# A change to a kernel

A Trainium2 kernel in raw Bass. Each change is traced through the code before it is run; then its result is given, and at the end why.

## The inputs

The reference program's inputs, by name, type and shape:

~~~text
L0_attn_resid_pre: float32 [4, 1024, 256]
L0_attn_W_Q: float32 [16, 256, 128]
L0_attn_W_K: float32 [16, 256, 128]
L0_attn_W_V: float32 [16, 256, 128]
L0_attn_W_O: float32 [16, 128, 256]
L0_attn_b_Q: float32 [16, 128]
L0_attn_b_K: float32 [16, 128]
L0_attn_b_V: float32 [16, 128]
L0_attn_b_O: float32 [256]
L0_ffn_wq_gate: int32 [704, 256]
L0_ffn_s_gate: float32 [704]
L0_ffn_wq_up: int32 [704, 256]
L0_ffn_s_up: float32 [704]
L0_ffn_wq_down: int32 [256, 704]
L0_ffn_s_down: float32 [256]
~~~

## The kernel

This version passes the check below. Parts that the changes do not touch are left out, as marked.

~~~python
from contextlib import ExitStack
import concourse.bass as bass
from concourse import mybir
ALU = mybir.AluOpType
ACT = mybir.ActivationFunctionType
AX_X = mybir.AxisListType.X
F32 = mybir.dt.float32
F32R = mybir.dt.float32r
BF16 = mybir.dt.bfloat16
I32 = mybir.dt.int32
P = 128
BATCH, SEQ, DM = 4, 1024, 256
HEADS, DH = 16, 128
HID = 704
TILES = SEQ // P
KD = DM // P
PAIRS = HEADS // 2
ITER_HEADS = 4
ITERS = HEADS // ITER_HEADS
SLOTS = ITER_HEADS * TILES
HALF = SEQ // 2
HT = -(-HID // P)
HT_AT = [min(P * t, HID - P) for t in range(HT)]
EPS_LN = 1e-5
EPS_ATTN = 1e-6
ZERO_POINT = 128.0
# ... lines 27 to 44 stand in the diff
def tile_chunks(tile):
    blocks = tile % TILES + 1
    at = chunks_until(tile) - CHUNKS[tile % TILES]
    return [(at + c, 4 * c, min(4, blocks - 4 * c)) for c in range(CHUNKS[tile % TILES])]
def pj_at(slot, last):
    if slot < 0 or slot % TILES >= 4 or (last and slot >= SLOTS - TILES):
        return None
    head = slot // TILES + 1
    return 4 * head + slot % TILES, head, slot % TILES
def vp_at(slot, last):
    if slot < 0 or slot % TILES not in (4, 6) or (last and slot >= SLOTS // 2):
        return None
    head = slot // TILES
# ... lines 58 to 66 stand in the diff
        def ps(name, shape, dt=F32):
            return ctx.enter_context(nc.psum_tensor(name, shape, dt))
        def sem(name):
            return ctx.enter_context(nc.semaphore(name))
# ... lines 71 to 74 left out
        wqkv = sb("wqkv", [P, 2, 2, KD, 3, 2 * DH], F32R)
        wo = sb("wo", [P, 2, 2, 2, DM], F32R)
        v_sb = sb("v_sb", [P, 2, 2, TILES, 2 * DH], F32R)
        qk = sb("qk", [P, 2, 2, 2, SEQ], F32R)
        wt = sb("wt", [P, 2, 2, TILES, 2 * P], F32R)
# ... lines 80 to 85 stand in the diff
        bias_sb = sb("bias_sb", [P, 2, BIAS_W])
        bo_sb = sb("bo_sb", [P, DM])
        sdn_sb = sb("sdn_sb", [P, DM])
        sgu_sb = sb("sgu_sb", [P, 2, HT])
# ... lines 90 to 95 left out
        rinv = sb("rinv", [P, 2 * TILES])
        stats = sb("stats", [P, TILES, 6])
        mv = sb("mv", [P, TILES, 2])
        rstd = sb("rstd", [P, 2, TILES])
        xn = e_sb[:, :, :].rearrange("p a n -> p (a n)")[:, 0:TILES * DM].rearrange("p (t d) -> p t d", d=DM)
        v_flat = v_sb[:, :, :, :, :].rearrange("p a b t n -> p a (b t n)")
        qk_flat = qk[:, :, :, :, :].rearrange("p a b c n -> p a (b c n)")
# ... lines 103 to 121 stand in the diff
        ln_aggr = sem("ln_aggr")
        ln_var = sem("ln_var")
        ln_std = sem("ln_std")
        ln_rstd = sem("ln_rstd")
        xn_ready = sem("xn_ready")
# ... lines 127 to 134 stand in the diff
        cos_done = sem("cos_done")
        sin_done = sem("sin_done")
        rot_done = sem("rot_done")
        qk_hi = sem("qk_hi")
        qk_lo = sem("qk_lo")
        vp_ready = sem("vp_ready")
        vraw_ready = sem("vraw_ready")
        v_hi = sem("v_hi")
        v_lo = sem("v_lo")
# ... lines 144 to 147 left out
        negmax_ready = sem("negmax_ready")
        exp_ready = sem("exp_ready")
        w_ready = sem("w_ready")
        sum_done = sem("sum_done")
        tp_ready = sem("tp_ready")
        wt_hi = sem("wt_hi")
        wt_lo = sem("wt_lo")
        z_ready = sem("z_ready")
        z_hi = sem("z_hi")
        z_lo = sem("z_lo")
        den_ready = sem("den_ready")
        rinv_ready = sem("rinv_ready")
# ... lines 160 to 166 stand in the diff
        h_hi = sem("h_hi")
        h_lo = sem("h_lo")
        dn_ready = sem("dn_ready")
# ... lines 170 to 192 stand in the diff
        @block.sync
        def _(sp):
            for dst, src in ((id_sb[:, :], ident), (cos_t[:, :], rope_cos), (sin_t[:, :], rope_sin),
# ... lines 196 to 228 stand in the diff
                r = c % RAW_RING
                for h in range(2):
                    sp.dma_start(swp[64 * h:64 * h + 64, r, :], raw[64 - 64 * h:128 - 64 * h, r, :])\
                        .then_inc(swap_in[r], 16)
            def slot(s, it, g, last):
# ... lines 234 to 266 stand in the diff
                    sp.dma_start(out[bass.ds(b, 1), HALF * c:HALF * (c + 1), :].rearrange("a (t p) d -> p (a t) d", p=P),
# ... lines 268 to 277 stand in the diff
                for n, (a, c) in enumerate(((0, 0), (0, 1), (1, 0))):
                    last = nc.tensor.matmul(dst, stat[a], mov[c], start=start and n == 0, stop=stop and n == 2,
                                            skip_group_check=not check)
                return last
            bank_user = [None]
            def wait_bank():
                if bank_user[0]:
                    pe.wait_ge(*bank_user[0])
# ... lines 286 to 302 left out
            def scores(tile, it):
                head, i = tile // TILES, tile % TILES
# ... lines 305 to 314 left out
            def transposes(tile, it):
                i = tile % TILES
                order = [i] + list(range(i)) if i % 2 else list(range(i + 1))
                pe.wait_ge(w_ready, it * SLOTS + tile + 1)
                for n, first, count in tile_chunks(tile):
                    pe.wait_ge(wt_lo, it * ITER_CHUNKS + n + 1)
                    for j in range(count):
                        k = order[first + j]
                        last = nc.tensor.transpose(tp[:, n % TP_RING, P * j:P * (j + 1)],
                                                   e_sb[:, tile % E_RING, P * k:P * (k + 1)], id_sb[:, :])
                    last.then_inc(tp_ready, 1)
            def weigh_values(pr, it):
                head, p = pr // 4, pr % 4
# ... lines 328 to 334 stand in the diff
                                   [wt[:, pr % 2, q, s, :] for q in range(2)], s == 0, s == 2 * p + 1)
# ... lines 336 to 369 stand in the diff
                    half, k = n // KD, n % KD
                    if k == 0:
                        pe.wait_ge(xn_ready, ln * 2 + half + 1)
                    pe.wait_ge(lt_lo, ln * 4 + n + 1)
# ... lines 374 to 377 left out
            def gate_up(u, b):
                c, h = u // HT, u % HT
                pe.wait_ge(h_ready, b * 2 * HT + u + 1)
# ... lines 381 to 386 left out
            def down(u, b):
                c, h = u // HT, u % HT
                rows = slice(P * h - HT_AT[h], P)
                pe.wait_ge(h_lo, b * 2 * HT + u + 1 + GU_RING)
# ... lines 391 to 397 left out
                if h == HT - 1:
                    last.then_inc(dn_ready, 1)
            pe.wait_ge(const_in, 16 * CONSTS)
# ... lines 401 to 430 stand in the diff
                down(2 * HT - 1, b)
        @block.scalar
# ... lines 433 to 443 stand in the diff
                act.wait_ge(rot_done, n + 1)
                at = 2 * DH + 2 * (head % 2) + c % 2
                nc.scalar.activation(raw[:, c % 2, :], mb[:, :], ACT.Identity,
                                     bias=bias_sb[:, head // 2 % 2, at:at + 1]).then_inc(raw_ready, 1)
            def qk_high(n, c, ring):
                act.wait_ge(rot_done, n + 1 + RAW_RING)
                copy(qk[:, ring, c % 2, 0, HALF * (c // 2):HALF * (c // 2 + 1)], swp[:, c % 2, :]).then_inc(qk_hi, 1)
            def v_high(n, ring, unit):
                act.wait_ge(vraw_ready, n + 1)
                copy(v_sb[:, ring, 0, 2 * unit:2 * unit + 2, :], vraw[:, :, :]).then_inc(v_hi, 1)
            def signs(tile, it):
                keys = P * (tile % TILES + 1)
                act.wait_ge(score_ready, it * SLOTS + tile + 1)
                nc.scalar.activation(sg[:, tile % E_RING, 0:keys], sc[:, tile % 2, 0:keys], ACT.Sign).then_inc(sign_ready, 1)
            def exps(tile, it):
                keys = P * (tile % TILES + 1)
# ... lines 460 to 501 stand in the diff
                    if c < 4:
                        raw_out(b * 64 + c, c, 0)
# ... lines 504 to 518 stand in the diff
                    nc.scalar.activation(raw[:, u % 2, :], sc[:, u % 2, 0:512], ACT.Silu,
                                         scale=sgu_sb[:, 0, u % HT:u % HT + 1]).then_inc(silu_ready, 1)
                silu(0)
                for u in range(2 * HT):
                    if u + 1 < 2 * HT:
                        silu(u + 1)
                    act.wait_ge(h_ready, b * 2 * HT + u + 1 + GU_RING)
                    copy(h_hl[0][:, u % HT, :], swp[:, u % 2, :]).then_inc(h_hi, 1)
        @block.vector
# ... lines 528 to 543 stand in the diff
                    nc.vector.bn_stats(stats[:, t, :], src[:, t, :]).then_inc(ln_stat, 1)
                dve.wait_ge(ln_stat, ln * TILES + TILES)
                take_waits(dve)
                for t in range(TILES):
                    nc.vector.bn_aggr(mv[:, t, :], stats[:, t, :]).then_inc(ln_aggr, 1)
                dve.wait_ge(ln_aggr, ln * TILES + TILES)
                nc.vector.tensor_scalar(rstd[:, 0, :], mv[:, :, 1], EPS_LN, None, ALU.add).then_inc(ln_var, 1)
                dve.wait_ge(ln_std, ln + 1)
                nc.vector.reciprocal(rstd[:, 0, :], rstd[:, 1, :]).then_inc(ln_rstd, 1)
                dve.wait_ge(ln_rstd, ln + 1)
# ... lines 554 to 558 left out
                for n in range(2 * KD):
                    half, k = n // KD, n % KD
                    dve.wait_ge(lt_hi, ln * 4 + n + 1)
                    at = slice(HALF * half, HALF * (half + 1))
# ... lines 563 to 568 left out
            def qk_low(n, c, ring):
                dve.wait_ge(qk_hi, n + 1)
                at = slice(HALF * (c // 2), HALF * (c // 2 + 1))
                low(qk[:, ring, c % 2, 1, at], swp[:, c % 2, :], qk[:, ring, c % 2, 0, at]).then_inc(qk_lo, 1)
            def v_bias(n, ring):
                dve.wait_ge(vp_ready, n + 1)
                dve.wait_ge(v_lo, n + 1)
                for j in range(2):
                    last = nc.vector.tensor_tensor(vraw[:, j, :], mb[:, 256 * j:256 * (j + 1)], bias_sb[:, ring, 0:2 * DH], ALU.add)
                last.then_inc(vraw_ready, 1)
            def maxima(tile, it):
                i = tile % TILES
                n, keys, ring = it * SLOTS + tile, P * (i + 1), tile % E_RING
                dve.wait_ge(sign_ready, n + 1)
                diag = sg[:, ring, P * i:keys]
                nc.vector.tensor_tensor(diag, diag, mask_sb[:, :], ALU.mult).then_inc(sign_masked, 1)
                dve.wait_ge(sign_masked, n + 1)
                take_waits(dve)
                nc.vector.tensor_tensor_reduce(e_sb[:, ring, 0:keys], sc[:, tile % 2, 0:keys], sg[:, ring, 0:keys],
                                               SCORE_SCALE, 0.0, ALU.mult, ALU.max, row_max[:, i:i + 1]).then_inc(abs_ready, 1)
                dve.wait_ge(abs_ready, n + 1)
                nc.vector.tensor_scalar(neg_max[:, i:i + 1], row_max[:, i:i + 1], -1.0, None, ALU.mult).then_inc(negmax_ready, 1)
            def sums(tile, it):
                keys = P * (tile % TILES + 1)
                dve.wait_ge(w_ready, it * SLOTS + tile + 1)
                nc.vector.tensor_reduce(row_sum[:, tile % 16:tile % 16 + 1], e_sb[:, tile % E_RING, 0:keys], AX_X, ALU.add,
                                        apply_absolute_value=True).then_inc(sum_done, 1)
            def accumulate(pr, it):
                n, at = it * ITER_PAIRS + pr, 2 * pr % 16
                dve.wait_ge(sum_done, it * SLOTS + 2 * pr + 2)
                nc.vector.tensor_scalar(den[:, at:at + 2], row_sum[:, at:at + 2], EPS_ATTN, None, ALU.add).then_inc(den_ready, 1)
                dve.wait_ge(den_ready, n + 1)
                nc.vector.reciprocal(rinv[:, at:at + 2], den[:, at:at + 2]).then_inc(rinv_ready, 1)
                dve.wait_ge(rinv_ready, n + 1)
                dve.wait_ge(wo_ready, n + 1)
# ... lines 604 to 642 stand in the diff
                    last = nc.vector.tensor_tensor(acc[:, t, :], xn[:, t, :], bo_sb[:, :], ALU.add)
# ... lines 644 to 666 stand in the diff
                    nc.vector.scalar_tensor_tensor(swp[:, u % 2, :], sc[:, u % 2, 512:1024], sgu_sb[:, 1, u % HT:u % HT + 1],
                                                   raw[:, u % 2, :], ALU.mult, ALU.mult).then_inc(h_ready, 1)
                def output(c):
                    dve.wait_ge(dn_ready, b * 2 + c + 1)
                    for j in range(2):
                        n = b * 4 + 2 * c + j
                        dve.wait_ge(y_done, n + 1)
                        for k in range(2):
                            last = nc.vector.tensor_tensor(vraw[:, k, :], tp[:, j, 256 * k:256 * (k + 1)], sdn_sb[:, :], ALU.mult)
# ... lines 676 to 682 left out
                for u in range(HT + 2, 2 * HT):
                    hidden(u)
# ... lines 685 to 695 stand in the diff
                nc.gpsimd.tensor_tensor(raw[:, c % 2, :], raw[:, c % 2, :], cos_t[:, HALF * (c // 2):HALF * (c // 2 + 1)],
                                        ALU.mult).then_inc(cos_done, 1)
            def rotate_add(n, c):
                pool.wait_ge(cos_done, n + 1)
                pool.wait_ge(sin_done, n + 1)
                nc.gpsimd.tensor_tensor(swp[:, c % 2, :], swp[:, c % 2, :], raw[:, c % 2, :], ALU.add).then_inc(rot_done, 1)
            def v_low(n, ring, unit):
                pool.wait_ge(v_hi, n + 1)
                at = slice(2 * unit, 2 * unit + 2)
                nc.gpsimd.tensor_tensor(v_sb[:, ring, 1, at, :], vraw[:, :, :], v_sb[:, ring, 0, at, :].bitcast(F32),
                                        ALU.subtract).then_inc(v_lo, 1)
            def weights(tile, it):
                keys = P * (tile % TILES + 1)
                pool.wait_ge(exp_ready, it * SLOTS + tile + 1)
# ... lines 710 to 717 stand in the diff
                    rotate_cos(it * (ITER_PJ // 2) + n // 2 + 1, c)
                    rotate_add(it * ITER_PJ + n, c)
                vp = vp_at(s - 2, last)
# ... lines 721 to 738 stand in the diff
                    nc.gpsimd.tensor_tensor(h_hl[1][:, u % HT, :], swp[:, u % 2, :], h_hl[0][:, u % HT, :].bitcast(F32),
                                            ALU.subtract).then_inc(h_lo, 1)
def kernel(L0_attn_resid_pre, L0_attn_W_Q, L0_attn_W_K, L0_attn_W_V, L0_attn_W_O, L0_attn_b_Q, L0_attn_b_K, L0_attn_b_V,
# ... lines 742 to 753 left out
    w_attn = np.concatenate([qkv.reshape(PAIRS, P, QKV_W), w_o.reshape(PAIRS, P, WO_W)], axis=2)
# ... lines 755 to 763 left out
    w_gu = np.stack([gate, up], axis=1).transpose(2, 0, 1, 3).reshape(P, GU_W)
    hidden = np.concatenate([np.arange(a, a + P) for a in HT_AT])
    w_dn = np.asarray(L0_ffn_wq_down).T[hidden].reshape(HT, P, DM).transpose(1, 0, 2).reshape(P, DN_W)
# ... lines 767 to 780 left out
~~~

## The check

Each version is built for the chip and then run in the instruction-level simulator with its race detector on. The run must end, and the outputs must be finite and agree with the reference within bounds. A version can fail by a data race, a semaphore race, a deadlock, NaN or inf, wrong values, a read of memory that it has not written, or a refusal by the build. The simulator fills memory that was never written with NaN and refuses most reads of bytes that still belong to an earlier tile.

## Change 1, to the kernel above

~~~diff
--- before.py
+++ after.py
@@ -27,18 +27,23 @@
 SCORE_SCALE = float(DH) ** -0.5
 QKV_W = KD * 3 * 2 * DH
 WO_W = 2 * DM
-PAIR_W = QKV_W + WO_W
+W_CHUNK = WO_W
+W_CHUNKS = (QKV_W + WO_W) // W_CHUNK
 GU_W = KD * 2 * HID
 DN_W = HT * DM
 BIAS_W = 2 * DH + 4
+FIRST_SLOT = 5
 CHUNKS = [-(-(i + 1) // 4) for i in range(TILES)]
 CHUNKS_BEFORE = [sum(CHUNKS[:i]) for i in range(TILES)]
 HEAD_CHUNKS = sum(CHUNKS)
 ITER_CHUNKS = HEAD_CHUNKS * ITER_HEADS
 ITER_PAIRS = SLOTS // 2
 ITER_PJ = 4 * ITER_HEADS
+ITER_WS = 2 * W_CHUNKS
+LAST_SLOT = FIRST_SLOT + SLOTS - 1
 ITER_VP = 2 * ITER_HEADS
-SCORE_RING, TP_RING, Z_RING, RAW_RING, VRAW_RING, GU_RING, ACC_RING, Y_RING = 2, 2, 1, 2, 1, 2, 4, 1
+SCORE_RING, TP_RING, RAW_RING, VRAW_RING, GU_RING, ACC_RING, Y_RING = 2, 2, 2, 1, 2, 4, 1
+WS_RING, FW_RING = 2, 4
 E_RING = 4
 def chunks_until(tile):
     return (tile // TILES) * HEAD_CHUNKS + CHUNKS_BEFORE[tile % TILES] + CHUNKS[tile % TILES]
@@ -58,9 +63,6 @@
     pair, unit = head // 2 + 1, 2 * (head % 2) + (slot % TILES - 4) // 2
     return 4 * pair + unit, pair, unit
 def build(nc, x, w_attn, biases, bo, rope_cos, rope_sin, mask, w_gu, w_dn, s_gu, s_dn, ident, out):
-    w_split = nc.dram_tensor("w_split", (PAIRS, P, 2 * PAIR_W), F32, kind="Internal").ap()
-    gu_split = nc.dram_tensor("gu_split", (P, 2 * GU_W), F32, kind="Internal").ap()
-    dn_split = nc.dram_tensor("dn_split", (P, 2 * DN_W), F32, kind="Internal").ap()
     with ExitStack() as ctx:
         def sb(name, shape, dt=F32):
             return ctx.enter_context(nc.sbuf_tensor(name, shape, dt))
@@ -80,6 +82,7 @@
         zt = sb("zt", [P, 2, 2, 2 * P], F32R)
         raw = sb("raw", [P, RAW_RING, HALF])
         swp = sb("swp", [P, RAW_RING, HALF])
+        w_stage = sb("w_stage", [P, WS_RING, W_CHUNK])
         vraw = sb("vraw", [P, 2, 2 * DH])
         e_sb = sb("e_sb", [P, E_RING, SEQ])
         sg = sb("sg", [P, E_RING, SEQ], BF16)
@@ -103,19 +106,23 @@
         gu_hl = [x_[:, 0, 0:GU_W].rearrange("p (k m n) -> p k m n", k=KD, m=2) for x_ in (v_flat, qk_flat)]
         h_hl = [x_[:, 1, 0:HT * HALF].rearrange("p (h n) -> p h n", h=HT) for x_ in (qk_flat, v_flat)]
         dn_hl = [wt[:, 0, q, 1:1 + HT, :] for q in range(2)]
-        stage = [[qk_flat[:, k // 2, (k % 2) * 2048 + 1024 * q:(k % 2) * 2048 + 1024 * (q + 1)] for q in range(2)]
-                 for k in range(4)]
+        fw_stage = [e_sb[:, 2, :], e_sb[:, 3, :], raw[:, :, :].rearrange("p a n -> p (a n)"),
+                    swp[:, :, :].rearrange("p a n -> p (a n)")]
+        fw = [(w_gu[:, HID * j:HID * (j + 1)], [gu_hl[q][:, j // 2, j % 2, :] for q in range(2)]) for j in range(2 * KD)]
+        half_dn = DN_W // 2
+        fw += [(w_dn[:, half_dn * j:half_dn * (j + 1)],
+                [dn_hl[q][:, HT // 2 * j:HT // 2 * (j + 1), :].rearrange("p h n -> p (h n)") for q in range(2)])
+               for j in range(2)]
         sc = ps("sc", [P, SCORE_RING, SEQ])
         tp = ps("tp", [P, TP_RING, 512])
         zp = ps("zp", [P, 512])
         mb = ps("mb", [P, 512])
         const_in = sem("const_in")
         passed = sem("passed")
-        prep_in = [sem(f"prep_in{k}") for k in range(3)]
-        prep_int = sem("prep_int")
-        prep_hi = sem("prep_hi")
-        prep_lo = sem("prep_lo")
-        prep_out = [sem(f"prep_out{k}") for k in range(4)]
+        ws_in = [sem(f"ws_in{k}") for k in range(WS_RING)]
+        ws_hi = sem("ws_hi")
+        ws_lo = sem("ws_lo")
+        bias_in = [sem(f"bias_in{k}") for k in range(2)]
         x_in = sem("x_in")
         acc_init = sem("acc_init")
         ln_stat = sem("ln_stat")
@@ -127,8 +134,6 @@
         lt_ready = sem("lt_ready")
         lt_hi = sem("lt_hi")
         lt_lo = sem("lt_lo")
-        wqkv_in = [sem(f"wqkv_in{k}") for k in range(2)]
-        wo_in = [sem(f"wo_in{k}") for k in range(2)]
         pj_ready = sem("pj_ready")
         raw_ready = sem("raw_ready")
         swap_in = [sem(f"swap_in{k}") for k in range(RAW_RING)]
@@ -160,7 +165,9 @@
         wo_ready = sem("wo_ready")
         acc_done = sem("acc_done")
         zero_done = sem("zero_done")
-        ffw_in = [sem(f"ffw_in{k}") for k in range(3)]
+        fw_in = [sem(f"fw_in{k}") for k in range(FW_RING)]
+        fw_hi = sem("fw_hi")
+        fw_lo = sem("fw_lo")
         gu_ready = sem("gu_ready")
         silu_ready = sem("silu_ready")
         h_ready = sem("h_ready")
@@ -170,23 +177,18 @@
         y_scaled = sem("y_scaled")
         y_done = sem("y_done")
         y_out = sem("y_out")
-        HALF_W = PAIR_W // 2
-        prep = [(w_attn[m, :, j * HALF_W:(j + 1) * HALF_W], HALF_W, False,
-                 [w_split[m, :, q * PAIR_W + j * HALF_W:q * PAIR_W + (j + 1) * HALF_W] for q in range(2)])
-                for m in range(PAIRS) for j in range(2)]
-        prep += [(w_gu[:, j * HID:(j + 1) * HID], HID, True,
-                  [gu_split[:, q * GU_W + j * HID:q * GU_W + (j + 1) * HID] for q in range(2)])
-                 for j in range(2 * KD)]
-        DN_C = DN_W // 2
-        prep += [(w_dn[:, j * DN_C:(j + 1) * DN_C], DN_C, True,
-                  [dn_split[:, q * DN_W + j * DN_C:q * DN_W + (j + 1) * DN_C] for q in range(2)])
-                 for j in range(2)]
-        ints_before = [sum(c[2] for c in prep[:n + 1]) for n in range(len(prep))]
         CONSTS = 7
-        def w_pair(m):
-            row = w_split[m:m + 1, :, :] if isinstance(m, int) else w_split[bass.ds(m, 1), :, :]
-            row = row.rearrange("a p n -> (a p) n").rearrange("p (q n) -> p q n", q=2)
-            return row[:, :, 0:QKV_W], row[:, :, QKV_W:PAIR_W]
+        def w_target(ring, chunk, part):
+            if chunk == W_CHUNKS - 1:
+                return wo[:, ring, part].rearrange("p h n -> p (h n)")
+            return wqkv[:, ring, part].rearrange("p k m n -> p (k m n)")[:, W_CHUNK * chunk:W_CHUNK * (chunk + 1)]
+        def w_split_at(slot):
+            if slot < FIRST_SLOT:
+                return None
+            for chunk, at in enumerate((8, 10, 12, 20)):
+                if slot >= at and (slot - at) % (2 * TILES) == 0:
+                    return (slot - at) // (2 * TILES), chunk
+            return None
         def take_waits(eng):
             eng.sem_inc(passed, 1)
         block = ctx.enter_context(nc.Block())
@@ -196,33 +198,20 @@
                              (bo_sb[:, :], bo),
                              (sdn_sb[:, :], s_dn), (sgu_sb[:, :, :], s_gu), (mask_sb[:, :], mask)):
                 sp.dma_start(dst, src).then_inc(const_in, 16)
-            def prep_store(n):
-                sp.wait_ge(prep_lo, n + 1)
-                for q in range(2):
-                    sp.dma_start(prep[n][3][q], stage[n % 4][q][:, 0:prep[n][1]].bitcast(F32))\
-                        .then_inc(prep_out[n % 4], 16)
-            for n, (src, width, is_int, _) in enumerate(prep):
-                if n >= 3:
-                    sp.wait_ge(prep_lo, n - 2)
-                dst = e_sb[:, n % 3, 0:width]
-                sp.dma_start(dst.bitcast(I32) if is_int else dst, src).then_inc(prep_in[n % 3], 16)
-                if n >= 2:
-                    prep_store(n - 2)
-            prep_store(len(prep) - 2)
-            prep_store(len(prep) - 1)
-            for k in range(4):
-                sp.wait_ge(prep_out[k], 32 * len(range(k, len(prep), 4)))
-            def load_wqkv(m, ring):
-                sp.dma_start(wqkv[:, ring].rearrange("p q k m n -> p q (k m n)").bitcast(F32), w_pair(m)[0])\
-                    .then_inc(wqkv_in[ring], 16)
+            def load_weights(n, m, chunk, ring):
+                at, size = W_CHUNK * chunk, W_CHUNK
+                sp.wait_ge(ws_lo, n + 1)
+                src = w_attn[m:m + 1, :, at:at + size] if isinstance(m, int) else w_attn[bass.ds(m, 1), :, at:at + size]
+                take_waits(sp)
+                sp.dma_start(w_stage[:, ring, :], src.rearrange("a p n -> (a p) n")).then_inc(ws_in[ring], 16)
+            def load_biases(m, ring):
                 src = biases[m:m + 1, :, :] if isinstance(m, int) else biases[bass.ds(m, 1), :, :]
-                sp.dma_start(bias_sb[:, ring, :], src.rearrange("a p n -> (a p) n")).then_inc(wqkv_in[ring], 16)
-            def load_wo(m, ring):
-                sp.dma_start(wo[:, ring].rearrange("p q h n -> p q (h n)").bitcast(F32), w_pair(m)[1])\
-                    .then_inc(wo_in[ring], 16)
+                sp.dma_start(bias_sb[:, ring, :], src.rearrange("a p n -> (a p) n")).then_inc(bias_in[ring], 16)
+            sp.dma_start(xn, x[0, :, :].rearrange("(t p) d -> p t d", p=P)).then_inc(x_in, 16)
             for m in range(2):
-                load_wqkv(m, m)
-                load_wo(m, m)
+                load_biases(m, m)
+                for chunk in range(W_CHUNKS):
+                    load_weights(W_CHUNKS * m + chunk, m, chunk, chunk % WS_RING)
             def swap(n, c):
                 sp.wait_ge(raw_ready, n + 1)
                 sp.wait_ge(qk_lo, n + 1)
@@ -234,33 +223,35 @@
                 pj = pj_at(s - 1, last)
                 if pj:
                     swap(it * ITER_PJ + pj[0], pj[2])
-                if s % (2 * TILES) == 6 and s < SLOTS:
-                    k = s // (2 * TILES)
-                    sp.wait_ge(raw_ready, it * ITER_PJ + 4 * (2 * k + 2))
-                    take_waits(sp)
-                    load_wqkv(k if last else g * 2 + k + 2, k % 2)
-                if s % (2 * TILES) == 1 and s > 1:
-                    k = s // (2 * TILES) - 1
-                    sp.wait_ge(wo_ready, it * ITER_PAIRS + 8 * (k + 1))
-                    take_waits(sp)
-                    load_wo(k if last else g * 2 + k + 2, k % 2)
+                ws = w_split_at(s + 2)
+                if ws and not (last and s + 2 > LAST_SLOT):
+                    k, chunk = ws
+                    m = k if last else g * 2 + k + 2
+                    if chunk == 0:
+                        sp.wait_ge(raw_ready, it * ITER_PJ + 4 * (2 * k + 2))
+                        take_waits(sp)
+                        load_biases(m, k % 2)
+                    load_weights(it * ITER_WS + W_CHUNKS * (k + 2) + chunk, m, chunk, chunk % WS_RING)
             with sp.Fori(0, BATCH) as b:
-                sp.dma_start(xn, x[bass.ds(b, 1), :, :].rearrange("a (t p) d -> p (a t) d", p=P)).then_inc(x_in, 16)
                 for c in range(4):
                     swap(b * 64 + c, c)
-                for s in range(2):
+                for s in range(FIRST_SLOT):
                     slot(s, b * ITERS, None, False)
                 with sp.Fori(0, ITERS - 1) as g:
-                    for s in range(2, SLOTS + 2):
+                    for s in range(FIRST_SLOT, FIRST_SLOT + SLOTS):
                         slot(s, b * ITERS + g, g, False)
-                for s in range(2, SLOTS + 2):
+                for s in range(FIRST_SLOT, LAST_SLOT + 1):
                     slot(s, b * ITERS + ITERS - 1, None, True)
-                sp.wait_ge(wo_ready, b * 64 + 64)
-                for q in range(2):
-                    sp.dma_start(gu_hl[q].rearrange("p k m n -> p (k m n)").bitcast(F32),
-                                 gu_split[:, q * GU_W:(q + 1) * GU_W]).then_inc(ffw_in[q], 16)
-                sp.dma_start(wt[:, 0, :, 1:1 + HT, :].rearrange("p q h n -> p q (h n)").bitcast(F32),
-                             dn_split.rearrange("p (q n) -> p q n", q=2)).then_inc(ffw_in[2], 16)
+                    if s == SLOTS + 1:
+                        sp.wait_ge(tp_ready, b * ITERS * ITER_CHUNKS + ITERS * ITER_CHUNKS)
+                        sp.wait_ge(sum_done, b * ITERS * SLOTS + ITERS * SLOTS)
+                        for n in range(FW_RING):
+                            src = fw[n][0]
+                            sp.dma_start(fw_stage[n][:, 0:src.shape[1]].bitcast(I32), src).then_inc(fw_in[n], 16)
+                for n in range(FW_RING, len(fw)):
+                    src = fw[n][0]
+                    sp.wait_ge(fw_lo, b * len(fw) + n - FW_RING + 1)
+                    sp.dma_start(fw_stage[n % FW_RING][:, 0:src.shape[1]].bitcast(I32), src).then_inc(fw_in[n % FW_RING], 16)
                 for c in range(2):
                     sp.wait_ge(y_done, b * 4 + 2 * c + 2 + Y_RING)
                     take_waits(sp)
@@ -268,10 +259,10 @@
                                  acc[:, 4 * c:4 * c + 4, :]).then_inc(y_out, 16)
                 sp.wait_ge(y_out, b * 32 + 32)
                 take_waits(sp)
+                sp.dma_start(xn, x[bass.ds((b + 1) % BATCH, 1), :, :].rearrange("a (t p) d -> p (a t) d", p=P))\
+                    .then_inc(x_in, 16)
             sp.wait_ge(y_out, 16 * 2 * BATCH)
-            for k in range(2):
-                sp.wait_ge(wqkv_in[k], 32 * (1 + BATCH * ITERS))
-                sp.wait_ge(wo_in[k], 16 * (1 + BATCH * ITERS))
+            sp.wait_ge(x_in, 16 * (BATCH + 1))
         @block.tensor
         def _(pe):
             def product(dst, stat, mov, start=True, stop=True, check=True):
@@ -328,7 +319,7 @@
                 pe.wait_ge(wt_lo, it * ITER_CHUNKS + chunks_until(2 * pr + 1) + TP_RING)
                 if p == 0 and head % 2 == 0:
                     pe.wait_ge(v_lo, it * ITER_VP + 2 * head + 4 + VRAW_RING)
-                pe.wait_ge(z_lo, it * ITER_PAIRS + pr + 1)
+                pe.wait_ge(acc_done, it * ITER_PAIRS + pr + ACC_RING)
                 for s in range(2 * p + 2):
                     key = 2 * p + 1 if s == 0 else s - 1
                     last = product(zp[:, 0:256], [v_sb[:, head // 2 % 2, q, key, DH * (head % 2):DH * (head % 2 + 1)] for q in range(2)],
@@ -336,34 +327,32 @@
                 last.then_inc(z_ready, 1)
             def project_out(pr, it):
                 head = pr // 4
-                pe.wait_ge(z_lo, it * ITER_PAIRS + pr + 1 + Z_RING)
-                wait_bank()
+                pe.wait_ge(z_lo, it * ITER_PAIRS + pr + 1)
                 if pr % 8 == 0:
-                    pe.wait_ge(wo_in[head // 2 % 2], it * 16 + 16)
+                    pe.wait_ge(ws_lo, it * ITER_WS + W_CHUNKS * (head // 2 + 1) + WS_RING)
                 for j in range(2):
-                    last = product(mb[:, 256 * j:256 * (j + 1)], [zt[:, pr % 2, q, P * j:P * (j + 1)] for q in range(2)],
+                    last = product(zp[:, 256 * j:256 * (j + 1)], [zt[:, pr % 2, q, P * j:P * (j + 1)] for q in range(2)],
                                    [wo[:, head // 2 % 2, q, head % 2, :] for q in range(2)])
                 last.then_inc(wo_ready, 1)
-                bank_user[0] = (acc_done, it * ITER_PAIRS + pr + 1 + ACC_RING)
             def slot(s, it, last):
+                if s >= 1 and not (last and s - 1 >= SLOTS):
+                    transposes(s - 1, it)
                 if not (last and s + 2 >= SLOTS):
                     scores(s + 2, it)
-                if s % 2 and s >= 3:
-                    project_out((s - 3) // 2, it)
-                if s % 2 == 0 and s >= 2:
-                    weigh_values((s - 2) // 2, it)
-                if not (last and s >= SLOTS):
-                    transposes(s, it)
+                if s % 2 and s >= 3 and not (last and s - 3 >= SLOTS):
+                    weigh_values((s - 3) // 2, it)
+                if s % 2 == 0 and s >= 4 and not (last and s - 4 >= SLOTS):
+                    project_out((s - 4) // 2, it)
                 pj, vp = pj_at(s, last), vp_at(s, last)
                 if pj:
                     n, head, c = pj
                     if c == 0 and head % 2 == 0:
-                        pe.wait_ge(wqkv_in[head // 2 % 2], it * 32 + 32 * (head // 4 + 1))
+                        pe.wait_ge(ws_lo, it * ITER_WS + W_CHUNKS * (head // 2 + 1) - 1 + WS_RING)
                     project_qk(it * ITER_PJ + n, head // 2 % 2, head % 2, c)
                 if vp:
                     n, pair, unit = vp
                     if unit == 0:
-                        pe.wait_ge(wqkv_in[pair % 2], it * 32 + 32 * (pair // 2 + 1))
+                        pe.wait_ge(ws_lo, it * ITER_WS + W_CHUNKS * (pair + 1) - 1 + WS_RING)
                     project_v(it * ITER_VP + n, pair % 2, unit)
             def norm_transposes(ln):
                 for n in range(2 * KD):
@@ -401,30 +390,29 @@
             with pe.Fori(0, BATCH) as b:
                 norm_transposes(b * 2)
                 pe.wait_ge(lt_lo, b * 8 + 4 + TP_RING)
-                pe.wait_ge(wqkv_in[0], b * 128 + 32)
+                pe.wait_ge(ws_lo, b * (ITERS * ITER_WS) + W_CHUNKS - 1 + WS_RING)
                 bank_user[0] = None
                 for c in range(4):
                     project_qk(b * 64 + c, 0, 0, c)
                     project_v(b * 32 + c, 0, c)
                 for tile in range(2):
                     scores(tile, b * ITERS)
-                for s in range(2):
+                for s in range(FIRST_SLOT):
                     slot(s, b * ITERS, False)
                 with pe.Fori(0, ITERS - 1) as g:
                     it = b * ITERS + g
-                    bank_user[0] = (raw_ready, it * ITER_PJ + pj_at(1, False)[0] + 1)
-                    for s in range(2, SLOTS + 2):
+                    bank_user[0] = (vraw_ready, it * ITER_VP + vp_at(FIRST_SLOT - 1, False)[0] + 1)
+                    for s in range(FIRST_SLOT, FIRST_SLOT + SLOTS):
                         slot(s, it, False)
                 it = b * ITERS + ITERS - 1
-                bank_user[0] = (raw_ready, it * ITER_PJ + pj_at(1, False)[0] + 1)
-                for s in range(2, SLOTS + 2):
+                bank_user[0] = (vraw_ready, it * ITER_VP + vp_at(FIRST_SLOT - 1, False)[0] + 1)
+                for s in range(FIRST_SLOT, LAST_SLOT + 1):
                     slot(s, it, True)
                 norm_transposes(b * 2 + 1)
                 pe.wait_ge(lt_lo, b * 8 + 8 + TP_RING)
-                for q in range(2):
-                    pe.wait_ge(ffw_in[q], b * 16 + 16)
+                pe.wait_ge(fw_lo, b * len(fw) + 2 * KD)
                 gate_up(0, b)
-                pe.wait_ge(ffw_in[2], b * 16 + 16)
+                pe.wait_ge(fw_lo, b * len(fw) + len(fw))
                 for u in range(1, 2 * HT):
                     gate_up(u, b)
                     down(u - 1, b)
@@ -433,11 +421,11 @@
         def _(act):
             def copy(dst, src):
                 return nc.scalar.activation(dst, src, ACT.Copy)
-            for n, (_, width, is_int, _) in enumerate(prep):
-                act.wait_ge(prep_int if is_int else prep_in[n % 3], ints_before[n] if is_int else 16 * (n // 3 + 1))
-                if n >= 4:
-                    act.wait_ge(prep_out[n % 4], 32 * (n // 4))
-                copy(stage[n % 4][0][:, 0:width], e_sb[:, n % 3, 0:width]).then_inc(prep_hi, 1)
+            def weights_high(n, loads, pair_ring, chunk, ring):
+                act.wait_ge(ws_in[ring], loads * 16)
+                copy(w_target(pair_ring, chunk, 0), w_stage[:, ring, :]).then_inc(ws_hi, 1)
+            for n in range(ITER_WS):
+                weights_high(n, n // WS_RING + 1, n // W_CHUNKS, n % W_CHUNKS, n % WS_RING)
             act.wait_ge(const_in, 16 * CONSTS)
             def raw_out(n, c, head):
                 act.wait_ge(pj_ready, n + 1)
@@ -460,42 +448,63 @@
                 act.wait_ge(negmax_ready, it * SLOTS + tile + 1 + SCORE_RING)
                 e = e_sb[:, tile % E_RING, 0:keys]
                 nc.scalar.activation(e, e, ACT.Exp, bias=neg_max[:, tile % TILES:tile % TILES + 1]).then_inc(exp_ready, 1)
+            def z_high(pr, it):
+                act.wait_ge(z_ready, it * ITER_PAIRS + pr + 1)
+                copy(zt[:, pr % 2, 0, :], zp[:, 0:256]).then_inc(z_hi, 1)
+            def wt_high(tile, it):
+                i = tile % TILES
+                for n, first, count in tile_chunks(tile):
+                    at = first + 1 - i % 2
+                    act.wait_ge(tp_ready, it * ITER_CHUNKS + n + 1)
+                    copy(wt[:, tile // 2 % 2, 0, at:at + count, P * (i % 2):P * (i % 2 + 1)],
+                         tp[:, n % TP_RING, 0:P * count].rearrange("p (j n) -> p j n", n=P)).then_inc(wt_hi, 1)
             def slot(s, it, last):
+                if s % 2 == 0 and s >= 4 and not (last and s - 4 >= SLOTS):
+                    z_high((s - 4) // 2, it)
                 pj = pj_at(s - 1, last)
                 if pj:
                     n, head, c = pj
+                    if c == 0 and head % 2 == 0:
+                        act.wait_ge(bias_in[head // 2 % 2], it * 16 + 16 * (head // 4 + 1))
                     raw_out(it * ITER_PJ + n, c, head)
-                if not (last and s + 2 >= SLOTS):
-                    signs(s + 2, it)
-                if not (last and s + 1 >= SLOTS):
-                    exps(s + 1, it)
-                if s % 2 == 0 and s >= 2:
-                    pr = (s - 2) // 2
-                    act.wait_ge(z_ready, it * ITER_PAIRS + pr + 1)
-                    copy(zt[:, pr % 2, 0, :], zp[:, 0:256]).then_inc(z_hi, 1)
                 if not (last and s >= SLOTS):
-                    i = s % TILES
-                    for n, first, count in tile_chunks(s):
-                        at = first + 1 - i % 2
-                        act.wait_ge(tp_ready, it * ITER_CHUNKS + n + 1)
-                        copy(wt[:, s // 2 % 2, 0, at:at + count, P * (i % 2):P * (i % 2 + 1)],
-                             tp[:, n % TP_RING, 0:P * count].rearrange("p (j n) -> p j n", n=P)).then_inc(wt_hi, 1)
+                    exps(s, it)
+                if s >= 1 and not (last and s - 1 >= SLOTS):
+                    wt_high(s - 1, it)
                 pj, vp = pj_at(s - 3, last), vp_at(s - 2, last)
                 if pj:
                     n, head, c = pj
                     qk_high(it * ITER_PJ + n, c, head % 2)
+                if not (last and s + 2 >= SLOTS):
+                    signs(s + 2, it)
                 if vp:
                     n, pair, unit = vp
                     v_high(it * ITER_VP + n, pair % 2, unit)
-            def norm(ln):
+                ws = w_split_at(s)
+                if ws:
+                    k, chunk = ws
+                    if chunk == W_CHUNKS - 1:
+                        act.wait_ge(wo_ready, it * ITER_PAIRS + 8 * (k + 1))
+                    n = W_CHUNKS * (k + 2) + chunk
+                    weights_high(it * ITER_WS + n, it * (ITER_WS // WS_RING) + n // WS_RING + 1, k % 2, chunk, n % WS_RING)
+            def ffn_weights_high(n, b):
+                act.wait_ge(fw_in[n % FW_RING], b * (16 * len(range(n % FW_RING, len(fw), FW_RING))) + 16 * (n // FW_RING + 1))
+                src, dst = fw[n]
+                nc.scalar.activation(dst[0], fw_stage[n % FW_RING][:, 0:src.shape[1]].bitcast(I32), ACT.Copy,
+                                     bias=-ZERO_POINT).then_inc(fw_hi, 1)
+            def norm(ln, b=None):
                 act.wait_ge(ln_var, ln + 1)
                 nc.scalar.activation(rstd[:, 1, :], rstd[:, 0, :], ACT.Sqrt).then_inc(ln_std, 1)
+                if b is not None:
+                    for n in range(FW_RING, len(fw)):
+                        ffn_weights_high(n, b)
                 for n in range(2 * KD):
                     half, k = n // KD, n % KD
                     act.wait_ge(lt_ready, ln * 4 + n + 1)
                     copy(xt[:, 0, k, HALF * half:HALF * (half + 1)], tp[:, n % TP_RING, :]).then_inc(lt_hi, 1)
             with act.Fori(0, BATCH) as b:
                 norm(b * 2)
+                act.wait_ge(bias_in[0], b * 64 + 16)
                 for c in range(6):
                     if c >= 2:
                         qk_high(b * 64 + c - 2, c - 2, 0)
@@ -504,15 +513,16 @@
                         v_high(b * 32 + c, 0, c)
                 for tile in range(2):
                     signs(tile, b * ITERS)
-                exps(0, b * ITERS)
-                for s in range(2):
+                for s in range(FIRST_SLOT):
                     slot(s, b * ITERS, False)
                 with act.Fori(0, ITERS - 1) as g:
-                    for s in range(2, SLOTS + 2):
+                    for s in range(FIRST_SLOT, FIRST_SLOT + SLOTS):
                         slot(s, b * ITERS + g, False)
-                for s in range(2, SLOTS + 2):
+                for s in range(FIRST_SLOT, LAST_SLOT + 1):
                     slot(s, b * ITERS + ITERS - 1, True)
-                norm(b * 2 + 1)
+                for n in range(FW_RING):
+                    ffn_weights_high(n, b)
+                norm(b * 2 + 1, b)
                 def silu(u):
                     act.wait_ge(gu_ready, b * 2 * HT + u + 1)
                     act.wait_ge(h_ready, b * 2 * HT + u + 1)
@@ -528,16 +538,9 @@
         def _(dve):
             def low(dst, whole, high):
                 return nc.vector.tensor_tensor(dst, whole, high.bitcast(F32), ALU.subtract)
-            for s, depth in ((negmax_ready, SCORE_RING), (wt_lo, TP_RING), (z_lo, Z_RING), (qk_lo, RAW_RING),
+            for s, depth in ((negmax_ready, SCORE_RING), (wt_lo, TP_RING), (qk_lo, RAW_RING),
                              (h_ready, GU_RING), (lt_lo, TP_RING), (acc_done, ACC_RING), (y_done, Y_RING)):
                 dve.sem_inc(s, depth)
-            for n, (_, width, is_int, _) in enumerate(prep):
-                if is_int:
-                    dve.wait_ge(prep_in[n % 3], 16 * (n // 3 + 1))
-                    src = e_sb[:, n % 3, 0:width]
-                    nc.vector.tensor_scalar(src, src.bitcast(I32), ZERO_POINT, None, ALU.subtract).then_inc(prep_int, 1)
-                dve.wait_ge(prep_hi, n + 1)
-                low(stage[n % 4][1][:, 0:width], e_sb[:, n % 3, 0:width], stage[n % 4][0][:, 0:width]).then_inc(prep_lo, 1)
             dve.wait_ge(const_in, 16 * CONSTS)
             def norm(ln, src):
                 for t in range(TILES):
@@ -604,39 +607,48 @@
                 dve.wait_ge(acc_done, n + 1)
                 for j in range(2):
                     row = acc[:, 2 * (pr % 4) + j, :]
-                    last = nc.vector.scalar_tensor_tensor(row, mb[:, 256 * j:256 * (j + 1)], rinv[:, at + j:at + j + 1], row,
+                    last = nc.vector.scalar_tensor_tensor(row, zp[:, 256 * j:256 * (j + 1)], rinv[:, at + j:at + j + 1], row,
                                                           ALU.mult, ALU.add)
                 last.then_inc(acc_done, 1)
+            def z_low(pr, it):
+                dve.wait_ge(z_hi, it * ITER_PAIRS + pr + 1)
+                low(zt[:, pr % 2, 1, :], zp[:, 0:256], zt[:, pr % 2, 0, :]).then_inc(z_lo, 1)
+            def wt_low(tile, it):
+                i = tile % TILES
+                for n, first, count in tile_chunks(tile):
+                    at = first + 1 - i % 2
+                    dve.wait_ge(wt_hi, it * ITER_CHUNKS + n + 1)
+                    hi, lo = [wt[:, tile // 2 % 2, q, at:at + count, P * (i % 2):P * (i % 2 + 1)] for q in range(2)]
+                    low(lo, tp[:, n % TP_RING, 0:P * count].rearrange("p (j n) -> p j n", n=P), hi).then_inc(wt_lo, 1)
             def slot(s, it, last):
-                if not (last and s >= SLOTS):
-                    sums(s, it)
+                if s % 2 == 0 and s >= 4 and not (last and s - 4 >= SLOTS):
+                    z_low((s - 4) // 2, it)
+                if not (last and s + 1 >= SLOTS):
+                    maxima(s + 1, it)
                 vp = vp_at(s - 1, last)
                 if vp:
                     n, pair, unit = vp
+                    if unit == 0:
+                        dve.wait_ge(bias_in[pair % 2], it * 16 + 16 * (pair // 2 + 1))
                     v_bias(it * ITER_VP + n, pair % 2)
-                if not (last and s + 2 >= SLOTS):
-                    maxima(s + 2, it)
-                if s % 2 == 0 and s >= 2:
-                    pr = (s - 2) // 2
-                    dve.wait_ge(z_hi, it * ITER_PAIRS + pr + 1)
-                    low(zt[:, pr % 2, 1, :], zp[:, 0:256], zt[:, pr % 2, 0, :]).then_inc(z_lo, 1)
-                if s % 2 and s >= 3:
-                    accumulate((s - 3) // 2, it)
-                if not (last and s >= SLOTS):
-                    i = s % TILES
-                    for n, first, count in tile_chunks(s):
-                        at = first + 1 - i % 2
-                        dve.wait_ge(wt_hi, it * ITER_CHUNKS + n + 1)
-                        hi, lo = [wt[:, s // 2 % 2, q, at:at + count, P * (i % 2):P * (i % 2 + 1)] for q in range(2)]
-                        low(lo, tp[:, n % TP_RING, 0:P * count].rearrange("p (j n) -> p j n", n=P), hi).then_inc(wt_lo, 1)
+                if s % 2 and s >= 5 and not (last and s - 5 >= SLOTS):
+                    accumulate((s - 5) // 2, it)
                 pj = pj_at(s - 2, last)
                 if pj:
                     n, head, c = pj
                     rotate_sin(it * (ITER_PJ // 2) + n // 2 + 1, c)
+                if s >= 1 and not (last and s - 1 >= SLOTS):
+                    sums(s - 1, it)
+                    wt_low(s - 1, it)
                 pj = pj_at(s - 3, last)
                 if pj:
                     n, head, c = pj
                     qk_low(it * ITER_PJ + n, c, head % 2)
+            def ffn_weights_low(n, b):
+                dve.wait_ge(fw_hi, b * len(fw) + n + 1)
+                src, dst = fw[n]
+                nc.vector.scalar_tensor_tensor(dst[1], fw_stage[n % FW_RING][:, 0:src.shape[1]].bitcast(I32), ZERO_POINT,
+                                               dst[0].bitcast(F32), ALU.subtract, ALU.subtract).then_inc(fw_lo, 1)
             with dve.Fori(0, BATCH) as b:
                 dve.wait_ge(x_in, b * 16 + 16)
                 for t in range(TILES):
@@ -644,23 +656,27 @@
                 last.then_inc(acc_init, 1)
                 norm(b * 2, xn)
                 dve.wait_ge(acc_init, b + 1)
+                dve.wait_ge(bias_in[0], b * 64 + 16)
                 v_bias(b * 32, 0)
                 for c in range(4):
                     if c < 3:
                         v_bias(b * 32 + c + 1, 0)
                     rotate_sin(b * 32 + c // 2 + 1, c)
                     qk_low(b * 64 + c, c, 0)
-                for tile in range(2):
-                    maxima(tile, b * ITERS)
-                for s in range(2):
+                maxima(0, b * ITERS)
+                for s in range(FIRST_SLOT):
                     slot(s, b * ITERS, False)
                 with dve.Fori(0, ITERS - 1) as g:
-                    for s in range(2, SLOTS + 2):
+                    for s in range(FIRST_SLOT, FIRST_SLOT + SLOTS):
                         slot(s, b * ITERS + g, False)
-                for s in range(2, SLOTS + 2):
+                for s in range(FIRST_SLOT, LAST_SLOT + 1):
                     slot(s, b * ITERS + ITERS - 1, True)
                 dve.wait_ge(acc_done, b * 64 + 64 + ACC_RING)
+                for n in range(FW_RING):
+                    ffn_weights_low(n, b)
                 norm(b * 2 + 1, acc)
+                for n in range(FW_RING, len(fw)):
+                    ffn_weights_low(n, b)
                 def hidden(u):
                     dve.wait_ge(silu_ready, b * 2 * HT + u + 1)
                     dve.wait_ge(h_lo, b * 2 * HT + u + 1)
@@ -685,11 +701,17 @@
                 output(1)
         @block.gpsimd
         def _(pool):
-            for s, depth in ((rot_done, RAW_RING), (v_lo, VRAW_RING), (h_lo, GU_RING)):
+            for s, depth in ((rot_done, RAW_RING), (v_lo, VRAW_RING), (h_lo, GU_RING), (ws_lo, WS_RING)):
                 pool.sem_inc(s, depth)
             for r in range(2):
                 for q in range(2):
                     nc.gpsimd.memset(wt[:, r, q, 0, 0:P].bitcast(F32), 0.0).then_inc(zero_done, 1)
+            def weights_low(n, pair_ring, chunk, ring):
+                pool.wait_ge(ws_hi, n + 1)
+                nc.gpsimd.tensor_tensor(w_target(pair_ring, chunk, 1), w_stage[:, ring, :],
+                                        w_target(pair_ring, chunk, 0).bitcast(F32), ALU.subtract).then_inc(ws_lo, 1)
+            for n in range(ITER_WS):
+                weights_low(n, n // W_CHUNKS, n % W_CHUNKS, n % WS_RING)
             pool.wait_ge(const_in, 16 * CONSTS)
             def rotate_cos(swaps, c):
                 pool.wait_ge(swap_in[c % 2], 32 * swaps)
@@ -710,8 +732,8 @@
                 e = e_sb[:, tile % E_RING, 0:keys]
                 nc.gpsimd.tensor_tensor(e, e, sg[:, tile % E_RING, 0:keys], ALU.mult).then_inc(w_ready, 1)
             def slot(s, it, last):
-                if not (last and s + 1 >= SLOTS):
-                    weights(s + 1, it)
+                if not (last and s >= SLOTS):
+                    weights(s, it)
                 pj = pj_at(s - 2, last)
                 if pj:
                     n, head, c = pj
@@ -721,18 +743,22 @@
                 if vp:
                     n, pair, unit = vp
                     v_low(it * ITER_VP + n, pair % 2, unit)
+                ws = w_split_at(s)
+                if ws:
+                    k, chunk = ws
+                    n = W_CHUNKS * (k + 2) + chunk
+                    weights_low(it * ITER_WS + n, k % 2, chunk, n % WS_RING)
             with pool.Fori(0, BATCH) as b:
                 for c in range(4):
                     v_low(b * 32 + c, 0, c)
                     rotate_cos(b * 32 + c // 2 + 1, c)
                     rotate_add(b * 64 + c, c)
-                weights(0, b * ITERS)
-                for s in range(2):
+                for s in range(FIRST_SLOT):
                     slot(s, b * ITERS, False)
                 with pool.Fori(0, ITERS - 1) as g:
-                    for s in range(2, SLOTS + 2):
+                    for s in range(FIRST_SLOT, FIRST_SLOT + SLOTS):
                         slot(s, b * ITERS + g, False)
-                for s in range(2, SLOTS + 2):
+                for s in range(FIRST_SLOT, LAST_SLOT + 1):
                     slot(s, b * ITERS + ITERS - 1, True)
                 for u in range(2 * HT):
                     pool.wait_ge(h_hi, b * 2 * HT + u + 1)
~~~

### Trace

1. Hunks, in order.
 - Constants: `W_CHUNK` = `WO_W` = 512, `W_CHUNKS` = 4, `FIRST_SLOT` = 5, `ITER_WS` = 8, `LAST_SLOT` = 36. `Z_RING` is dropped; `WS_RING` = 2 and `FW_RING` = 4 are added.
 - The DRAM split tensors and the prep phase go. `w_stage` (SBUF) arrives.
 - `fw_stage`/`fw` alias `e_sb` slots 2, 3, `raw` and `swp`.
 - Semaphores `ws_*`, `bias_in`, `fw_*` replace `prep_*`, `wqkv_in`, `wo_in`, `ffw_in`.
 - SP: staged weights, biases, FFN loads, early `x` load.
 - PE: `project_out` moves from `mb` to `zp`; the slot order changes.
 - ACT, DVE, Pool: weight splits and new slot offsets.

2. Space. `w_stage` adds 2*512*4 = 4096 bytes per partition. Printed tensors: `wqkv` 24576, `wo` 8192, `v_sb`, `qk` and `wt` 32768 each, `zt` 4096, `raw` 4096, `swp` 4096, `w_stage` 4096, `vraw` 2048, `e_sb` 16384, `sg` 8192, `bias_sb` 2080, `bo_sb` and `sdn_sb` 1024 each, `sgu_sb` 48, `rinv`, `stats`, `mv`, `rstd` 384: 178,640. The unprinted names (`id_sb`, `cos_t`, `sin_t`, `mask_sb`, `xt`, `acc`, four row vectors) infer to at most 512+4096+4096+512+16384+8192+192 = 33,984 from their uses. That gives 212,624, against the roughly 208 KiB (212,992) that the Trainium skill's SBUF page calls usable. It fits by about 200 bytes, with inferred shapes. PSUM stays at 16 KiB.

3. Weight schedule. `w_split_at` fires at slots 8, 10, 12, 20 (k=0) and 24, 26, 28, 36 (k=1), so n = 8..15 in ascending order. Slot 36 is inside 5..36. SP looks two slots ahead: s=6 through s=34.
 Ring reuse: `sp.wait_ge(ws_lo, n + 1)` with 2 preloaded means splits 0..n-2 are finished. n=10 at SP s=10 needs n=8, done in Pool slot 8; n=13 at s=24 needs n=11, done in slot 20. No circle.
 `ws_in`: n=8 waits for 5 loads on ring 0; four were initial. Agrees.

4. PE waits on weights. Head 2: 4*2-1 = 7 splits plus 2 covers n=4..6. Head 4: 11 covers n=8..10, finished at slot 12, before PE slot 24. `project_out` for pr=0 needs 4, for pr=8 needs 8; the latter's `wo` chunk was split at slot 36 of the previous iteration, which is slot 4 of this one. At the batch start, b*32+3+2 is right.

5. Are old weights still read when overwritten? Chunk 0 enters `wqkv` ring 0 at ACT slot 8; heads 0 and 1 left `mb` through `raw_out` by slot 4, and pair 0's V work went through `v_high`. Ring 1 at slot 24: head 3's `raw_out` ran by slot 20. `wo` at slot 20 waits `wo_ready` for pr 0..7, whose last `project_out` is PE slot 18; at slot 36, pr 15 at slot 34. Pool follows through `ws_hi`. Closed.

6. Biases. Ring 0's reload at s=6 waits `raw_ready` >= it*16+8, which is head 1 finished. The V bias was consumed by slot 31 of the previous iteration, and `v_high` on ACT preceded that `raw_out`. Counts: head 4 asks it*16+32, that is, initial plus it+1 loads. The next batch asks b*64+16 = 16*(1+4b). Successive loads on one semaphore are separated by ACT's wait. Nobody waits on `bias_in` for the final batch's last loads, and nobody reads them; SP's last waits, on `y_out` and `x_in`, are for later DMAs of the same queue.

7. `zp` now holds both z (columns 0:256) and the projection (0:512), one bank. `weigh_values` waits `acc_done` >= pr+4 with 4 preloaded, so accumulation pr-1 is finished. `project_out` waits `z_lo` >= pr+1, now without a preload, so both z reads are finished. `accumulate` waits `wo_ready`. Could the second half's `first_mm` spoil the first? The PSUM page of the Trainium skill says bits are cleared, not data, and the first half's group is already complete. Closed.

8. Deadlock through the new slot order? Odd s: PE `weigh_values` needs `accumulate(pr-1)` in DVE slot s. Before it DVE needs `maxima(s+1)`, fed by ACT slot s-1, and `v_bias`, fed by PE slot s-1. Even s: PE `project_out` needs `z_low`, first in DVE slot s, fed by ACT's first action, fed by PE slot s-1. `transposes(s-1)` needs Pool slot s-1. `wt_high(s-1)` precedes `signs(s+2)` on ACT, while PE transposes before scoring. At s=6, `scores(8)` waits `qk_lo` >= it*16+8, which with 2 preloaded needs `qk_low` only through DVE slot 4, so it resolves. SP's swap waits for `qk_low(n-2)` in DVE slot s, and its consumer is DVE slot s+1. No cycle.

9. Rings. `maxima(s+1)` overwrites `e_sb` of tile s-3, whose transposes were covered by `wt_low(s-3)` in DVE slot s-2. `signs(s+2)` overwrites `sg` of tile s-2; `wt_high(s-1)` on ACT implies `w_ready` past it. `wt`: pair p's first transposes follow `weigh_values(p-2)` on PE, and matmuls complete in order. `mb`: the seed `vp_at(4)` gives n=4, and slot 36 gives n=12, which is (it+1)*8+4. They agree at loop re-entry.

10. Last slots: `weigh_values` ends at 33, `project_out` at 34, `accumulate` at 35; all are within 36.

11. FFN staging. At s=33 SP waits for all `tp_ready` and `sum_done`, so `e_sb` 2 and 3 are free. `raw` and `swp` finished with head 3's rotation, behind the scores. Are `v` ring 0 and `qk` ring 0 free? Their readers are pr 0..7 and head 2, long past; last-iteration writes to V stop before slot 16. `dn_hl` in `wt` ring 0 is written only after `fw_lo`, after DVE's `acc_done` wait.
 Counts: 6 chunks; `fw_in[0]`, `fw_in[1]` gain 32 per batch, the others 16, as the `len(range(...))` expression gives. Chunk 4 waits `fw_lo` b*6+1, supplied before DVE enters `norm`; ACT splits 4 and 5 before its `lt_hi` copies, without needing `fw_lo` from them. Widths 704 and 768 fit 1024. (int-128)-high is the right low part. The engines' operands are all SBUF. Whether Copy takes a float bias: ACTIVATE's bias may be an immediate, by the skill's ScalarE page.

12. `xn` reload: SP waits `y_out` first, so `acc` and `xn` readers are finished; `x_in` b*16+16 matches the initial load plus one per batch. `xn` covers `e_sb` slots 0 and 1 only, disjoint from `fw_stage`.

13. Weighing. The riskiest new access is the projection into `zp`, closed by `pe.wait_ge(acc_done, it * ITER_PAIRS + pr + ACC_RING)` with the `z_lo` wait. Residual doubt lies in the tight SBUF total and the unprinted lines. The forecast is a pass.

Verdict before the run: it passes the check (chance of passing: 80 in 100).

### Result

The version passed the check.

## Why change 1 passed

A near version failed with a data race:

~~~text
PsumBankConflict: PSUM bank conflict (core 0): DVE READ(mb) and the earlier PE WRITE(mb) both use PSUM bank 7, partitions 0-31, and nothing orders them: the earlier instruction is PE instruction #277 and engine DVE is only synchronized with PE instructions through #271.
Prior Instruction I-1017 :  PE Matmult out=[dt.float32@mb_set:[[512, 128], [1, 512]]] in=[dt.float32r@xt_set+1024:[[4096, 128], [1, 512]], dt.float32r@wqkv_set+5632:[[6144, 128], [1, 128]]] start_tensor_calc=False stop_tensor_calc=True tile_size=(128, 128) tile_position=(0, 0)  update:S[pj_ready]++1
[cut]
~~~

From that version to this one:

~~~diff
--- before.py
+++ after.py
@@ -608,5 +608,5 @@
                 for j in range(2):
                     row = acc[:, 2 * (pr % 4) + j, :]
-                    last = nc.vector.scalar_tensor_tensor(row, mb[:, 256 * j:256 * (j + 1)], rinv[:, at + j:at + j + 1], row,
+                    last = nc.vector.scalar_tensor_tensor(row, zp[:, 256 * j:256 * (j + 1)], rinv[:, at + j:at + j + 1], row,
                                                           ALU.mult, ALU.add)
                 last.then_inc(acc_done, 1)
~~~

The change moves the output projection from `mb` to `zp`: `project_out` now writes `product(zp[:, 256 * j:256 * (j + 1)], ...)`, and it drops `wait_bank()` and its `bank_user` entry. The riskiest place is therefore the reader, which has to move too. `accumulate` does so with `zp[:, 256 * j:256 * (j + 1)]`, after `dve.wait_ge(wo_ready, n + 1)`.

The shared bank is then closed on all sides. `project_out` waits for `z_lo`, so both reads of z are finished. `accumulate` waits for `wo_ready`. The next `weigh_values` waits `acc_done` at `it * ITER_PAIRS + pr + ACC_RING`, which with 4 preloaded means pair pr-1 has been accumulated.

The near version differs only in that `accumulate` still reads `mb`. Its message shows a DVE read of `mb` against a PE matmul that writes `mb` from `xt_set` and `wqkv_set` and increments `pj_ready`: a Q/K projection. DVE was synchronized with PE only through #271, the write was #277. `wo_ready` says nothing about that later projection, and `mb` no longer holds the attention output at all. The rule, two engines in one bank and quadrant must be ordered, comes from the message and the PSUM skill page.

On a chip. No chip run of this version is shown, and a pass in the simulator leaves that open.

The trace in hindsight. Step 7 decided it: it names three of the waits that order `zp`. It does not quote the moved operand of `accumulate`, the line the near version lacks; step 13 names only the writer.

Step 5 is right in "pr 15 at slot 34": `project_out((s - 4) // 2, it)` gives pr 15 at s = 34, so that number holds, and 18 gives pr 7; recounted, both stand. Step 4's 7, 11 and 4 plus 2 also recount.

Step 9 is incomplete on `mb`: it checks the re-entry seed, not who still reads the bank. Step 11 is false in "last-iteration writes to V stop before slot 16": `vp_at(s - 2, last)` lets `v_high` and `v_low` write the unit projected in slot 14 during slot 16; it goes to ring 1, which `gu_hl` does not use, and slot 16 is long before the FFN loads, so nothing breaks. The pass settles the SBUF fit of step 2, which used inferred shapes, and the legality of the float bias in step 11.

To carry over. When a matmul result moves to another PSUM bank, check that every reader moved with it, and that the waits around the new bank order its old writer, new writer and both readers.
